# A change to a kernel

A Trainium2 kernel in raw Bass. Each change is traced through the code before it is run; then its result is given, and at the end why.

## The inputs

From the reference program:

~~~python
kernel_name = 'mk_seq_postln_d1_jaxref_r2_db3043'
_drawn_inputs = setup_inputs
def setup_inputs(seed: int=0):
    np.random.seed(seed)
    _w = jnp.asarray
    def _L0_attn_setup():
        import jax, jax.numpy as jnp
        import numpy as np
        import math
        D_MODEL = 512
        NHEAD = 16
        M = 128
        D_K = D_MODEL // NHEAD
        EPS = 1e-06
        def create_orf(key, d_k, m):
            k1, k2 = jax.random.split(key)
            n_blocks = math.ceil(m / d_k)
            blocks = jax.random.normal(k1, (n_blocks, d_k, d_k), dtype=jnp.float32)
            q, _ = jnp.linalg.qr(blocks)
            scale = jnp.linalg.norm(jax.random.normal(k2, (m, d_k), dtype=jnp.float32), axis=1)
            return scale[:, None] * q.reshape(-1, d_k)[:m]
        def feature_map(x, orf):
            m, d_k = orf.shape
            proj = x @ orf.T / d_k ** 0.25
            norm = jnp.sum(x * x, axis=-1, keepdims=True) / (2.0 * math.sqrt(d_k))
            return (jnp.exp(proj - norm) + EPS) / math.sqrt(m)
        key = jax.random.key(seed)
        ks = jax.random.split(key, 10)
        s = 1.0 / math.sqrt(D_MODEL)
        inp = {'x': jax.random.normal(ks[0], (4, 2048, D_MODEL), dtype=jnp.float32)}
        names = ['q', 'k', 'v', 'o']
        for i, n in enumerate(names):
            inp[f'W{n}'] = jax.random.uniform(ks[1 + 2 * i], (D_MODEL, D_MODEL), dtype=jnp.float32, minval=-s, maxval=s)
            inp[f'b{n}'] = jax.random.uniform(ks[2 + 2 * i], (D_MODEL,), dtype=jnp.float32, minval=-s, maxval=s)
        inp['orf'] = create_orf(ks[9], D_K, M)
        return inp
    _L0_attn_in = _L0_attn_setup()
    def _L0_ffn_setup():
        import jax, jax.numpy as jnp
        import numpy as np
        EPS = 1e-05
        @jax.custom_vjp
        def ste_quantize(w):
            scale = jnp.maximum(jnp.mean(jnp.abs(w)), EPS)
            return jnp.clip(jnp.round(w / scale), -1.0, 1.0)
        def _ste_fwd(w):
            return (ste_quantize(w), None)
        def _ste_bwd(_, g):
            return (g,)
        ste_quantize.defvjp(_ste_fwd, _ste_bwd)
        key = jax.random.key(seed)
        k1, k2 = jax.random.split(key)
        x = jax.random.normal(k1, (8, 4096, 512), dtype=jnp.float32)
        weight = jax.random.normal(k2, (512, 512), dtype=jnp.float32) * 0.02
        return {'x': x, 'weight': weight}
    _L0_ffn_in = _L0_ffn_setup()
    _d = {'L0_attn_x': _L0_attn_in['x'], 'L0_attn_Wq': _L0_attn_in['Wq'], 'L0_attn_bq': _L0_attn_in['bq'], 'L0_attn_Wk': _L0_attn_in['Wk'], 'L0_attn_bk': _L0_attn_in['bk'], 'L0_attn_Wv': _L0_attn_in['Wv'], 'L0_attn_bv': _L0_attn_in['bv'], 'L0_attn_Wo': _L0_attn_in['Wo'], 'L0_attn_bo': _L0_attn_in['bo'], 'L0_attn_orf': _L0_attn_in['orf'], 'L0_ffn_weight': _L0_ffn_in['weight']}
    _x0 = _d['L0_attn_x']
    _d['L0_attn_x'] = jax.random.normal(jax.random.fold_in(jax.random.key(seed), 1), (8, 1024, 512), dtype=_x0.dtype)
    del _x0
    return _d
def setup_inputs(seed=0):
    import zlib
    import numpy as np
    out = dict(_drawn_inputs(seed))
    spreads = {}
    factors = {}
    for name, (base, spread) in spreads.items():
        noise = np.random.default_rng([zlib.crc32(name.encode()), seed]).standard_normal(out[name].shape)
        drawn = base * np.exp(spread * noise) if base else spread * noise
        out[name] = jnp.asarray(drawn.astype(out[name].dtype))
    for name, factor in factors.items():
        out[name] = (out[name] * factor).astype(out[name].dtype)
    return out
~~~

## The kernel

This version passes the check below. Parts that the changes do not touch are left out, as marked.

~~~python
import math
from contextlib import ExitStack
import concourse.bass as bass
from concourse import mybir
F32, F32R = mybir.dt.float32, mybir.dt.float32r
ACT, ALU = mybir.ActivationFunctionType, mybir.AluOpType
B, L, D, H, DH, M = 8, 1024, 512, 16, 32, 128
P = 128
KT = D // P
TT = L // P
HG = 4
NG = H // HG
NU = 2 * NG
HALF = L // 2
EPS, LN_EPS, W_EPS = 1e-6, 1e-5, 1e-5
C_EXP = DH ** -0.25
A_SQ = math.sqrt(1.0 / (2.0 * math.sqrt(DH)) / C_EXP)
QK = 3 * DH + 2
WARM = 24
KK = 2 * DH + 4
def is_key(u):
    return u % 2 == 0
def unit_stages(b, u):
    g = u // 2
    def later(k):
        n = NU * b + u + k
        return (n // NU, n % NU) if n < NU * B else None
    def project(unit, h, part):
        return [("P", *unit, h, part)] if unit else []
    def take(kind, unit, h):
        return [(kind, *unit, h)] if unit else []
    def f(*tiles):
        return [("F", b, u, n) for n in tiles]
    def xt(*tiles):
        return [("XT", b + 1, t) for t in tiles] if b + 1 < B else []
# ... lines 36 to 39 left out
    lift = [("LIFT", *two), ("NL", *two)] if two else []
    if is_key(u):
        st = [[("ST", b - 1, t)] if u == 0 and b else [] for t in (TT - 2, TT - 1)]
        half = [("G", b, g, r) for r in range(4)]
# ... lines 44 to 55 left out
    kv = [("G", b, g, r) for r in range(4, 8)]
    if u < NU - 1:
        seq = p[0] + f(0, 1)
        if u == 1 and b == 0:
            seq += [("WS", 0)]
        if b + 1 == B and u == NU - 3:
            seq += p[1] + s0 + l0 + kv + f(2, 3) + p[2] + f(4, 5) + s1 + q0 + [("KVT", b, g)] + f(6, 7) + l1 + [("GG", b, g, 0)] + q1 + norm + lift
            seq += [("GG", b, g, 1), ("R", b, g, 0)] + [("LR", b, t) for t in range(4)]
        elif u < NU - 3:
            seq += kv + f(2, 3) + p[1] + [("KVT", b, g)] + s0 + l0 + f(4, 5) + p[2] + f(6, 7) + s1 + q0 + [("GG", b, g, 0)]
            seq += l1 + p[3] + [("R", b, g, 0), ("GG", b, g, 1)] + q1 + norm + lift
        else:
# ... lines 68 to 70 left out
            seq += [("LR", b, t) for t in range(4)]
        seq += [("R", b, g, 1)] if b + 1 < B or u < NU - 3 else []
        if u == 1 and b == 0:
            seq += [("WF", 0, 0)]
# ... lines 75 to 89 left out
def last_output_stages(b):
    def o(t, *chunks):
        return [("OK", b, t, k) for k in chunks or range(KT)]
    g = NG - 1
    seq = o(3) + [("AG", b, k, 1) for k in range(3)] + [("R", b, g, 1, 0), ("AG", b, g, 1, 0), ("YT", b, 0), ("LN", b, 3), ("Y", b, 1)]
    seq += [("A", b, 5)] + o(4, 0, 1, 2) + [("YT", b, 1), ("FF", b, 0), ("R", b, g, 1, 1), ("AG", b, g, 1, 1), ("Y", b, 2)]
    seq += [("A", b, 6), ("A", b, 7)]
    for t in range(4, TT):
        seq += o(t, 3) + [("LN", b, t)] + (o(t + 1, 0, 1, 2) if t + 1 < TT else []) + [("YT", b, t - 2), ("ST", b, t - 4), ("Y", b, t - 1), ("FF", b, t - 3)]
    seq += [("YT", b, TT - 2), ("ST", b, TT - 4), ("Y", b, TT - 1), ("FF", b, TT - 3), ("YT", b, TT - 1), ("FF", b, TT - 2)]
    return seq + [("ST", b, TT - 3), ("FF", b, TT - 1), ("ST", b, TT - 2), ("ST", b, TT - 1)]
def output_stages(b):
# ... lines 102 to 104 left out
    def v(t):
        return [("V", b + 1, t)]
    seq = [("O", b, 0), ("LN", b, 0), ("A", b, 2), ("R", b, NG - 1, 1, 0), ("O", b, 1), ("LN", b, 1), ("Y", b, 0), ("A", b, 3)]
    seq += [("O", b, 2), ("YT", b, 0), ("LN", b, 2), ("Y", b, 1)] + v(1) + [("FF", b, 0), ("YT", b, 1)]
    for t in range(3, TT):
        seq += ([("A", b, t + 1)] if t + 1 < TT else []) + [("O", b, t), ("LN", b, t), ("Y", b, t - 1), ("ST", b, t - 3)]
        seq += [("FF", b, t - 2)] + v(t - 1) + [("YT", b, t - 1)]
        if t == 3:
            seq += [("R", b, NG - 1, 1, 1)]
        if t == 4:
            seq += [("Q", b + 1, 1, 1), ("N", b + 1, 1)]
    seq += [("Y", b, TT - 1)] + v(TT - 1) + [("FF", b, TT - 2), ("ST", b, TT - 3), ("YT", b, TT - 1)]
    return seq + [("P", b + 1, 2, 0, 0), ("P", b + 1, 2, 0, 1), ("LIFT", b + 1, 1), ("FF", b, TT - 1), ("NL", b + 1, 1)]
def projected(u, h):
    return [("P", 0, u, h, 0), ("P", 0, u, h, 1), ("S", 0, u, h), ("L", 0, u, h), ("Q", 0, u, h)]
def first(kind, *tiles):
    return [(kind, 0, t) for t in tiles]
PROLOGUE = [("W", 0, 0, 0), ("W", 0, 0, 1)] + first("XT", 0) + [("W", 0, 0, 2), ("W", 0, 0, 3)] + first("LW", 1)
# ... lines 123 to 128 left out
SCHEDULE = list(PROLOGUE)
for _b in range(B):
    for _u in range(NU):
        SCHEDULE += unit_stages(_b, _u)
    SCHEDULE += output_stages(_b)
RING = {"V": (0, 1), "P": (0, 1), "O": (0, 1), "FF": (0, 1), "F": (2, 3, 4), "YT": (2, 3, 4)}
def ring(stage):
    if stage[0] == "OK":
        return (0, 1) if stage[2] < 2 else (0, 1, 2, 3, 4)
    if stage[0] in ("YT", "FF") and stage[1] + 1 == B:
        return (0, 1, 2, 3, 4)
    return RING.get(stage[0])
# ... lines 141 to 162 left out
def attention_kernel(nc, x, xt, wq, wk, wv, wo, wff, bias, bo, orf, out):
# ... lines 164 to 167 left out
    with ctx:
        def sb(name, shape, dt=F32):
            return ctx.enter_context(nc.sbuf_tensor(name, shape, dt))
        def sem(name):
            return ctx.enter_context(nc.semaphore(name))
        WH = {w: sb(f"W{w}_hi", [P, KT, D], F32R) for w in "qkvo"}
        WL = {w: sb(f"W{w}_lo", [P, KT, D], F32R) for w in "qkvo"}
        WT3 = sb("W_ternary", [P, KT, D], F32R)
        XH, XL = sb("x_hi", [P, KT, L], F32R), sb("x_lo", [P, KT, L], F32R)
        VA = sb("values_then_attention", [P, TT, D])
        ST = sb("stacks", [P, 2, 4 * L], F32R)
        EH, EL = sb("unit_hi", [P, 2, L], F32R), sb("unit_lo", [P, 2, L], F32R)
        SQ = sb("squares", [P, L])
        FE = sb("features", [P, 8, HG, M + 1])
        XR = sb("rows", [P, 4, D])
        BO = sb("out_bias", [P, D])
        ident = sb("ident", [P, P])
        WQS = sb("orf_query", [P, HG, M], F32R)
        MA = sb("orf_key_a", [P, 2 * M], F32R)
        MB = sb("orf_key_b", [P, 2, 2 * M], F32R)
        ones = sb("ones", [P, P])
        KVS = sb("kv_ksum", [P, 2, 2 * P])
        KVT = sb("kv_ksum_t", [P, 2 * P])
        TQ, NT = sb("squares_turned", [P, HALF]), sb("norms_turned", [P, DH])
        NN = sb("norm_rows", [P, 2, 2, DH], F32R)
        DR = sb("den", [P, 2, HALF])
        DT = sb("dens_turned", [P, 16 * (DH + 2)])
        cols = sb("cols", [P, 128])
        def col(a, n=1):
            return cols[:, a:a + n]
        BC, ABC, BVC = col(0, NU), col(NU, NU), col(2 * NU, KT)
        EPSL, EXPO, EV = col(21), col(22), col(23)
        NSUM = col(96, DH)
        SC, HS, NHS = col(25), col(26), col(27)
        RSUM, CC, WSUM = col(28, 2 * NG), col(36, 2 * NG), col(44, KT)
# ... lines 203 to 205 left out
        def ln(kind, t, a, n=1):
            return stats[:, kind, t % 4, a:a + n]
        PS = [ctx.enter_context(nc.psum_tensor(f"ps{i}", [P, 512], F32)) for i in range(8)]
        ND, DN = PS[5:7], PS[7]
        class Signal:
            def __init__(self, name, per, credit=0, step=1):
                self.sem, self.per, self.credit, self.step = sem(name), per, credit, step
            def nth(self, batch, k):
                return (self.credit + k + batch * self.per) * self.step
        t_v, t_p = Signal("v_done", TT), Signal("p_done", 2 * NU)
        t_kvt = Signal("kvt_done", NG, 1)
        t_f, t_g, t_gg = Signal("f_done", 8 * NU, 9), Signal("g_done", 8 * NG), Signal("gg_done", 2 * NG, 1)
        t_o, t_yt, t_ff = Signal("o_done", TT), Signal("yt_done", TT), Signal("ff_done", TT, 1)
        a_xhi, a_v, a_p = Signal("x_hi_ready", TT), Signal("v_ready", TT), Signal("unit_hi_sq_ready", 4 * NU)
        a_exp, a_kc = Signal("features_ready", 8 * NU), Signal("kv_copied", 3 * NG)
        a_c = Signal("eps_sums_ready", 2 * NG)
        a_ahi = Signal("a_hi_ready", TT)
        a_y, a_yhi, a_out = Signal("y_ready", TT), Signal("y_hi_ready", TT), Signal("out_ready", TT)
        v_xlo, v_plo, v_n = Signal("x_lo_ready", 4, 4), Signal("unit_lo_ready", 2 * NU), Signal("norms_ready", 3 * NU, 2)
        v_sq, v_ns = Signal("squares_read", 2 * NU, 2), Signal("squares_summed", 2 * NU, 2)
        v_ks = Signal("features_added", 7 * NG)
        v_kvc = Signal("kv_ready", NG)
        v_dt, v_dr = Signal("den_turned", 2 * NG, 1), Signal("den_steps", 2 * 2 * NG)
        v_rc, v_a = Signal("reciprocal_ready", 2 * NG, 0, 2), Signal("attention_ready", 2 * NG, 2, 2)
        v_alo, v_ylo = Signal("a_lo_ready", TT, TT), Signal("y_lo_ready", TT, 2)
        v_ln = [Signal("ln1_steps", 3 * TT, 1), Signal("ln2_steps", 3 * TT, 4)]
        g_xlo = Signal("x_lo_ready_pool", 4)
        g_xb = Signal("x_plus_bias_ready", TT)
        a_ghi, v_glo = Signal("group_hi_ready", 0), Signal("group_lo_ready", 0)
        groups = [stage[2:] for stage in SCHEDULE if stage[0] == "AG"]
        g_ln = [Signal("ln1_scale_ready", 3 * TT), Signal("ln2_scale_ready", 3 * TT)]
        d_xl = [Signal(f"x_loaded{t}", 1, 0, 16) for t in range(TT)]
        d_xr = [Signal(f"rows_loaded{t}", 1, 0, 16) for t in range(TT)]
        d_st = [Signal(f"rows_stored{s}", TT // 4, 1, 16) for s in range(4)]
        def x_split(b, t):
            if b == 0:
                return v_xlo.sem, t + 1
            return (v_xlo.sem, v_xlo.nth(b, t + 1)) if t < 4 else (g_xlo.sem, g_xlo.nth(b - 1, t - 3))
        KEY_LIFTS, QUERY_LIFTS = 10, 12
        lifted = [Signal("keys_lifted", NG * KEY_LIFTS, 1, 16), Signal("queries_lifted", NG * QUERY_LIFTS, 1, 16)]
        KEY_NORMS, QUERY_NORMS = 4, 2
        n_lifted = [Signal("norms_lifted_even", NG * KEY_NORMS, 0, 16), Signal("norms_lifted_odd", NG * QUERY_NORMS, 0, 16)]
        def unit_lifted(eng, b, u):
            sig, count = lifted[u % 2], (KEY_LIFTS if is_key(u) else QUERY_LIFTS) * (u // 2 + 1)
            eng.wait_ge(sig.sem, sig.nth(b, count))
        def norms_lifted(eng, b, u):
            sig = n_lifted[u % 2]
            if b or u >= 0:
                eng.wait_ge(sig.sem, sig.nth(b, (KEY_NORMS if is_key(u) else QUERY_NORMS) * (u // 2 + 1)))
        s_ld, s_k, s_act, s_pool = (sem(n) for n in ("setup_loaded", "setup_consts", "setup_w_hi", "setup_ones"))
        s_wlo, s_chain, s_cols, s_orf = (sem(n) for n in ("setup_w_lo", "setup_chain", "setup_columns", "setup_orf"))
        s_bvo, s_bo, s_abs, s_sum, s_scale, s_tern = (sem(n) for n in (
            "setup_bias_product", "setup_bias", "setup_w_abs", "setup_w_sum", "setup_w_scale", "setup_ternary"))
        s_pin, s_bld, s_ones = sem("carries_a_wait"), sem("setup_bo_loaded"), sem("setup_ones_written")
        s_wv = [sem(f"setup_wv{k}") for k in range(KT)]
        s_w = [sem(f"setup_w_{w}") for w in "kqof"]
        staged_a = FE[:, 0:4].rearrange("p a h m -> p (a h m)")[:, 0:KT * D].rearrange("p (k o) -> p k o", k=KT)
        raw = {"v": staged_a, "k": XR[:, :, :], "q": staged_a, "o": XR[:, :, :]}
        raw_ff = XR[:, :, :]
        orf_t = DR[:, 1, 0:P]
        bv_rep = DR[:, 0, :]
        rounded = WT3[:, 0, 0:M]
        masks = KVS[:, 0:2, :].rearrange("p a (b m) -> p (a b) m", m=M)
        def x_stage(b, t):
            flat = XR[:, t % 4, :] if b else VA[:, t, :]
            return flat.rearrange("p (k c) -> p k c", k=KT)
        def normed(b, t):
            return XR[:, t % 4, :] if b + 1 < B else VA[:, t, :]
        last_hi, last_lo = (X[:, :, :].rearrange("p k (s d) -> p (k s) d", d=D) for X in (XH, XL))
        def group_tokens(g, at):
            t0, n = (4 * at[0], 4) if len(at) == 1 else (4 * at[0] + 2 * at[1], 2)
            return slice(t0, t0 + n), slice(P * g, P * (g + 1))
        def turned_rows(b, t):
            if b + 1 < B:
                return ST[:, 1, 2048:2560], ST[:, 1, 2560:3072]
            return last_hi[:, t, :], last_lo[:, t, :]
        def x_rows(t):
            return XR[:, t, :].rearrange("p (a m) -> p a m", a=HG) if t < 4 else FE[:, t - 4, :, 0:M]
        def old_bank(stage):
            kind, b, k = stage[:3]
            if kind == "V":
                return a_v, a_v.nth(b, k + 1)
            if kind == "P":
                return v_plo, v_plo.nth(b, 2 * k + stage[3] + 1)
            if kind in ("O", "OK"):
                return v_ln[0], v_ln[0].nth(b, 3 * k + 1)
            if kind == "FF":
                return v_ln[1], v_ln[1].nth(b, 3 * k + 1)
            if kind == "F":
                return a_exp, a_exp.nth(b, 8 * k + stage[3] + 1)
            return v_ylo, v_ylo.nth(b, k + 1)
        BANKING = bank_uses(SCHEDULE)
        def steps():
            for stage, (bank, old) in zip(SCHEDULE, BANKING):
                ps = None if bank is None else PS[bank]
                yield stage[0], stage[1], stage[2:], ps, old
        block = ctx.enter_context(nc.Block())
        @block.sync
        def _(sp):
            def by_chunk(w):
                return w.rearrange("p (k o) -> p k o", k=KT)
            def load_x(b, t):
                sp.dma_start(x_stage(b, t), xt_tiles[b, t]).then_inc(d_xl[t].sem, 16)
            for k in range(KT):
                sp.dma_start(raw["v"][:, k, :], by_chunk(wv)[:, k, :]).then_inc(s_wv[k], 16)
                if k == 0:
                    load_x(0, 0)
            for t in range(1, 4):
                load_x(0, t)
            sp.dma_start(raw["k"], by_chunk(wk)).then_inc(s_w[0], 16)
            for t in range(4, TT):
                load_x(0, t)
            sp.dma_start(BO[:, :], bo.unsqueeze(0).broadcast_to([P, D])).then_inc(s_bld, 16)
            for sig in lifted:
                sp.sem_inc(sig.sem, sig.credit * sig.step)
            def wait(semaphore, value):
                sp.wait_ge(semaphore, value)
                sp.sem_inc(s_pin, 1)
            def load_rows(b, t):
                sp.dma_start(x_rows(t), x_tiles[b, t].rearrange("p (a m) -> p a m", a=HG)).then_inc(d_xr[t].sem, 16)
            for kind, b, at, _, _ in steps():
                if kind == "LW":
                    n = at[0]
                    if n < 3:
                        wait(s_wlo, 4 * n)
                    else:
                        wait(s_wlo, 16)
                        wait(s_bvo, 1)
                    dst, src = ((raw["q"], wq), (raw["o"], wo), (raw_ff, wff))[n - 1]
                    sp.dma_start(dst, by_chunk(src)).then_inc(s_w[n], 16)
                elif kind == "LX":
                    t = at[0]
                    if t < 4:
                        wait(d_st[t].sem, d_st[t].nth(b - 1, 0))
                        if b == 1:
                            wait(s_tern, KT)
                    else:
                        wait(*x_split(b, t - 4))
                    load_x(b, t)
                elif kind == "LR":
                    t = at[0]
                    if t >= 4:
                        wait(t_gg.sem, t_gg.nth(b, 2 * NG))
                    elif b + 1 < B:
                        wait(*x_split(b + 1, t + 4))
                    else:
                        wait(d_st[t].sem, d_st[t].nth(b, 0))
                    load_rows(b, t)
                elif kind == "LIFT":
                    u = at[0]
                    slot = ST[:, u % 2, :].bitcast(F32)
                    hi, lo, sig = EH[:, u % 2, :].bitcast(F32), EL[:, u % 2, :].bitcast(F32), lifted[u % 2]
                    wait(t_f.sem, t_f.nth(b, 8 * (u - 1)))
                    wait(a_p.sem, a_p.nth(b, 4 * u + 3))
                    if u == 1:
                        wait(v_plo.sem, v_plo.nth(b, 2 * u + 2))
                        for h in (3, 0, 1, 2):
                            if h == 0:
                                wait(t_o.sem, t_o.nth(b, 0))
                            elif h == 2:
                                wait(t_ff.sem, t_ff.nth(b, 0))
                            c = slice(L * h, L * (h + 1))
                            for r, src in ((0, hi), (2 * DH, hi), (DH, lo)):
                                sp.dma_start(slot[r:r + DH, c], src[DH * h:DH * (h + 1), :]).then_inc(sig.sem, 16)
                        continue
                    for h in range(HG):
                        src = hi[DH * h:DH * (h + 1), :]
                        if is_key(u):
                            r, c = 2 * DH * (h % 2), L * (h // 2)
                            sp.dma_start(slot[r:r + DH, c:c + L], src).then_inc(sig.sem, 16)
                        else:
                            sp.dma_start(slot[0:DH, L * h:L * (h + 1)], src).then_inc(sig.sem, 16)
                            sp.dma_start(slot[2 * DH:3 * DH, L * h:L * (h + 1)], src).then_inc(sig.sem, 16)
                    if is_key(u):
                        for p in range(2):
                            sp.dma_start(slot[0:2 * DH, L * (2 + p):L * (3 + p)],
                                         hi[2 * DH * p:2 * DH * (p + 1), :]).then_inc(sig.sem, 16)
                    wait(v_plo.sem, v_plo.nth(b, 2 * u + 2))
                    for h in range(HG):
                        r, c = (2 * DH * (h % 2) + DH, L * (h // 2)) if is_key(u) else (DH, L * h)
                        sp.dma_start(slot[r:r + DH, c:c + L], lo[DH * h:DH * (h + 1), :]).then_inc(sig.sem, 16)
        @block.gpsimd
        def _(pool):
            filled = [1]
            def fill_where(t, base, pattern, cm, fill):
                pool.wait_ge(s_k, filled[0])
                filled[0] += 1
                nc.gpsimd.affine_select(out=t, in_=t, compare_op=ALU.not_equal, fill=fill, base=base,
                                        pattern=pattern, channel_multiplier=cm).then_inc(s_k, 1)
            nc.gpsimd.memset(ones[:, :], 1.0).then_inc(s_ones, 1)
            nc.gpsimd.memset(ident[:, :], 0.0)
            nc.gpsimd.memset(KVS[:, 0:2, :], 0.0)
            nc.gpsimd.memset(EXPO, -0.5)
            nc.gpsimd.memset(EPSL, EPS * L)
            for t in (WQS, MA, MB):
                last = nc.gpsimd.memset(t[:].bitcast(F32), 0.0)
            last.then_inc(s_k, 1)
            fill_where(ident[:, :], 0, [[-1, P]], 1, 1.0)
            k_rows = masks[2 * DH:KK].rearrange("p (a b) m -> p a b m", a=2)
            fill_where(k_rows, 0, [[0, 2], [-1, 2], [0, M]], 1, -1.0)
            fill_where(k_rows, -2, [[0, 2], [-1, 2], [0, M]], 1, -1.0)
            nc.gpsimd.memset(masks[3 * DH:QK], -1.0).then_inc(s_k, 1)
            pool.wait_ge(s_wlo, 12)
            nc.gpsimd.memset(FE[:, :, :, M:M + 1], 1.0).then_inc(s_pool, 1)
            def layer_scale(k, b, t):
                sig, n = g_ln[k], 3 * t
                pool.wait_ge(v_ln[k].sem, v_ln[k].nth(b, 3 * t + 3))
                nc.gpsimd.tensor_scalar(ln(k, t, 8), ln(k, t, 7), LN_EPS, None, ALU.add).then_inc(sig.sem, 1)
                pool.wait_ge(sig.sem, sig.nth(b, n + 1))
                nc.gpsimd.tensor_tensor(ln(k, t, 10), ln(k, t, 8), EXPO, ALU.pow).then_inc(sig.sem, 1)
                pool.wait_ge(sig.sem, sig.nth(b, n + 2))
                nc.gpsimd.tensor_scalar(ln(k, t, 11), ln(k, t, 6), ln(k, t, 10), -1.0, ALU.mult, ALU.mult).then_inc(sig.sem, 1)
            def wait(semaphore, value):
                pool.wait_ge(semaphore, value)
                pool.sem_inc(s_pin, 1)
            def lift_norms(b, u):
                slot = ST[:, u % 2, :].bitcast(F32)
                wait(t_f.sem, t_f.nth(b, 8 * (u - 1)))
                if u == 1:
                    wait(t_ff.sem, t_ff.nth(b, 0))
                wait(v_n.sem, v_n.nth(b, 3 * u + 3))
                for part in range(2):
                    if is_key(u):
                        for p in range(2):
                            row, c = 2 * DH + 2 * part, L * (2 + p)
                            pool.dma_start(slot[row:row + 2, c:c + L].rearrange("o (t c) -> o t c", c=DH),
                                           NN[2 * DH * p:2 * DH * (p + 1), u % 2, part, :].bitcast(F32))\
                                .then_inc(n_lifted[0].sem, 16)
                    else:
                        row = 3 * DH + part
                        pool.dma_start(slot[row:row + 1, :].rearrange("o (t c) -> o t c", c=DH),
                                       NN[:, u % 2, part, :].bitcast(F32)).then_inc(n_lifted[1].sem, 16)
            for kind, b, at, _, _ in steps():
# ... lines 439 to 441 left out
                elif kind == "XT" and b and t >= 4:
                    c = slice(P * t, P * (t + 1))
                    pool.wait_ge(a_xhi.sem, a_xhi.nth(b, t + 1))
                    nc.gpsimd.tensor_tensor(XL[:, :, c], x_stage(b, t), XH[:, :, c].bitcast(F32),
                                            ALU.subtract).then_inc(g_xlo.sem, 1)
                elif kind == "A":
                    pool.wait_ge(d_xr[t].sem, d_xr[t].nth(b, 1))
                    if b + 1 == B and t < 2:
                        pool.wait_ge(v_kvc.sem, v_kvc.nth(b, NG))
                    elif b + 1 == B and t < 4:
                        pool.wait_ge(v_glo.sem, v_glo.nth(0, 5))
                    if b == 0 and t == 0:
                        pool.wait_ge(s_bo, 1)
                    nc.gpsimd.tensor_tensor(x_rows(t), x_rows(t), BO[:, :].rearrange("p (a m) -> p a m", a=HG), ALU.add).then_inc(g_xb.sem, 1)
                elif kind == "LN":
                    layer_scale(0, b, t)
# ... lines 458 to 460 left out
        def _(act):
            for sig in d_st:
                act.sem_inc(sig.sem, sig.credit * sig.step)
            act.dma_start(BC, bias[:, 0:NU]).then_inc(s_ld, 16)
            act.dma_start(BVC, bias[:, NU:NU + KT]).then_inc(s_ld, 16)
            act.dma_start(orf_t, orf).then_inc(s_ld, 16)
            def split_hi(b, t):
                act.wait_ge(v_a.sem, v_a.nth(b, 6 + t // 4) + t % 4 // 2 + 1)
                if t < 2:
                    act.wait_ge(t_f.sem, t_f.nth(b, 8 * NU))
                else:
                    act.wait_ge(t_o.sem, t_o.nth(b, t - 1))
                nc.scalar.activation(ST[:, 1, D * (t % 2):D * (t % 2 + 1)], VA[:, t, :], ACT.Copy).then_inc(a_ahi.sem, 1)
            def apply_norm(k, b, t):
                act.wait_ge(g_ln[k].sem, g_ln[k].nth(b, 3 * t + 3))
                row = normed(b, t)
                nc.scalar.activation(row, row, ACT.Identity, scale=ln(k, t, 10), bias=ln(k, t, 11))\
                    .then_inc((a_y, a_out)[k].sem, 1)
            for kind, b, at, ps, _ in steps():
# ... lines 480 to 491 left out
                elif kind == "XT":
                    act.wait_ge(d_xl[u].sem, d_xl[u].nth(b, 1))
                    if b:
                        act.wait_ge(t_p.sem, t_p.nth(b - 1, 2 * NU - 1 + u // 4))
                    nc.scalar.activation(XH[:, :, P * u:P * (u + 1)], x_stage(b, u), ACT.Copy).then_inc(a_xhi.sem, 1)
                elif kind == "V":
# ... lines 498 to 500 left out
                elif kind == "S":
                    h, half = at[1], slice(HALF * at[1], HALF * (at[1] + 1))
                    if b == 0 and u == 0 and h == 0:
                        act.wait_ge(s_cols, 1)
# ... lines 505 to 511 left out
                elif kind == "F":
# ... lines 513 to 517 left out
                    if u == 0:
                        act.wait_ge(t_gg.sem, t_gg.nth(b, 0))
                    elif is_key(v):
                        act.wait_ge(t_g.sem, t_g.nth(b, 4 * v + r + 1))
                        act.wait_ge(v_ks.sem, v_ks.nth(b, 7 * (v // 2) + max(r, 1)))
                    else:
                        act.wait_ge(t_gg.sem, t_gg.nth(b, v - 1 + r // 4 + 1))
                    nc.scalar.activation(FE[:, n % 8, :, 0:M], ps[:, :].rearrange("p (a m) -> p a m", a=HG),
                                         ACT.Exp, scale=C_EXP).then_inc(a_exp.sem, 1)
                elif kind == "G" and at[1] == 7:
# ... lines 528 to 546 left out
                elif kind == "AG":
                    tiles, c = group_tokens(u, at[1:])
                    if len(at) == 2:
                        act.wait_ge(v_a.sem, v_a.nth(b, 2 * u + at[1] + 1))
                        act.wait_ge(t_p.sem, t_p.nth(b, 2 * NU))
                    else:
                        act.wait_ge(v_a.sem, v_a.nth(b, 2 * u + at[1]) + at[2] + 1)
                    nc.scalar.activation(last_hi[:, tiles, c], VA[:, tiles, c], ACT.Copy).then_inc(a_ghi.sem, 1)
                elif kind == "Y":
                    apply_norm(0, b, u)
                elif kind == "YT":
                    act.wait_ge(t_yt.sem, t_yt.nth(b, u + 1))
                    nc.scalar.activation(turned_rows(b, u)[0], ps[:, :], ACT.Copy).then_inc(a_yhi.sem, 1)
                elif kind == "ST":
                    apply_norm(1, b, u)
                    act.wait_ge(a_out.sem, a_out.nth(b, u + 1))
                    act.dma_start(out_tiles[b, u], normed(b, u)).then_inc(d_st[u % 4].sem, 16)
            for sig in d_st:
                act.wait_ge(sig.sem, sig.nth(B, 0))
        @block.vector
        def _(dve):
            for sig in (v_a, v_alo, v_ylo, v_ln[0], v_ln[1], v_dt, v_sq, v_ns, v_n):
                dve.sem_inc(sig.sem, sig.credit * sig.step)
            chain = [0]
            def link(ins):
                chain[0] += 1
                ins.then_inc(s_chain, 1)
                dve.wait_ge(s_chain, chain[0])
            def constant_columns():
                dve.wait_ge(s_k, 5)
                dve.wait_ge(s_ld, 16 * 3)
                nc.vector.tensor_scalar(ABC, BC, A_SQ, None, ALU.mult)
                for k in range(KT):
                    last = nc.vector.tensor_scalar(bv_rep[:, P * k:P * (k + 1)], ones[:, :], BVC[:, k:k + 1], None, ALU.mult)
                last.then_inc(s_cols, 1)
            def constant_rows():
                wT = orf_t
                for r in range(2):
                    for h in range(HG):
                        nc.vector.tensor_copy(WQS[DH * r:DH * (r + 1), h, :], wT[DH * r:DH * (r + 1), 0:M])
                for r in range(4):
                    a = r // 2
                    nc.vector.tensor_copy(MA[DH * r:DH * (r + 1), M * a:M * (a + 1)], wT[DH * r:DH * (r + 1), 0:M])
                link(nc.vector.tensor_copy(rounded, wT[:, 0:M]))
                for h in range(HG):
                    r = slice(2 * DH, 3 * DH)
                    nc.vector.tensor_tensor(WQS[r, h, :], wT[r, 0:M], rounded[r, :].bitcast(F32), ALU.subtract)
                for p in range(2):
                    for a in range(2):
                        r = slice(DH * a, DH * (a + 1))
                        nc.vector.tensor_tensor(MB[r, p, M * a:M * (a + 1)], wT[r, 0:M], rounded[r, :].bitcast(F32), ALU.subtract)
                nc.vector.tensor_copy(WQS[3 * DH:QK, :, :], masks[3 * DH:QK])
                last = nc.vector.tensor_copy(MB[2 * DH:KK, :, :].rearrange("p a (b m) -> p (a b) m", b=2), masks[2 * DH:KK])
                last.then_inc(s_orf, 1)
            def weight_scale():
                dve.wait_ge(s_sum, 1)
                link(nc.vector.reduce_sum(SC, ND[1][:, 0:KT], axis=mybir.AxisListType.X))
                link(nc.vector.tensor_scalar(SC, SC, 1.0 / (D * D), W_EPS, ALU.mult, ALU.max))
                link(nc.vector.tensor_scalar(HS, SC, 0.5, None, ALU.mult))
                nc.vector.tensor_scalar(NHS, SC, -0.5, None, ALU.mult).then_inc(s_scale, 1)
            def ternary(k):
                dve.wait_ge(s_scale, 1)
                link(nc.vector.tensor_scalar(WT3[:, k, :], raw_ff[:, k, :], NHS, None, ALU.is_lt))
                nc.vector.scalar_tensor_tensor(out=WT3[:, k, :], in0=raw_ff[:, k, :], scalar=HS, in1=WT3[:, k, :].bitcast(F32),
                                               op0=ALU.is_gt, op1=ALU.subtract).then_inc(s_tern, 1)
            def layer_stats(k, b, t, source):
                sig, row, n = v_ln[k], normed(b, t), 3 * t
                source().then_inc(sig.sem, 1)
                dve.wait_ge(sig.sem, sig.nth(b, n + 1))
                nc.vector.bn_stats(ln(k, t, 0, 6), row).then_inc(sig.sem, 1)
                dve.wait_ge(sig.sem, sig.nth(b, n + 2))
                dve.sem_inc(s_pin, 1)
                nc.vector.bn_aggr(ln(k, t, 6, 2), ln(k, t, 0, 6)).then_inc(sig.sem, 1)
            def add_features(b, g, r):
                if r == 0:
                    return
                dve.wait_ge(a_exp.sem, a_exp.nth(b, 16 * g + r + 1))
                total = DR[:, 0, :].rearrange("p (a m) -> p a m", a=HG)
                if r == 1:
                    dve.wait_ge(v_a.sem, v_a.nth(b, max(2 * g - 1, 0)))
                    ins = nc.vector.tensor_tensor(total, FE[:, 0, :, 0:M], FE[:, 1, :, 0:M], ALU.add)
                else:
                    dve.wait_ge(v_ks.sem, v_ks.nth(b, 7 * g + r - 1))
                    ins = nc.vector.tensor_tensor(total, total, FE[:, r, :, 0:M], ALU.add)
                ins.then_inc(v_ks.sem, 1)
            def split_lo(b, t):
                dve.wait_ge(a_ahi.sem, a_ahi.nth(b, t + 1))
                nc.vector.tensor_tensor(ST[:, 1, 1024 + D * (t % 2):1024 + D * (t % 2 + 1)], VA[:, t, :],
                                        ST[:, 1, D * (t % 2):D * (t % 2 + 1)].bitcast(F32), ALU.subtract).then_inc(v_alo.sem, 1)
            for kind, b, at, ps, _ in steps():
# ... lines 637 to 653 left out
                elif kind == "XT" and (b == 0 or u < 4):
                    dve.wait_ge(a_xhi.sem, a_xhi.nth(b, u + 1))
                    c = slice(P * u, P * (u + 1))
                    nc.vector.tensor_tensor(XL[:, :, c], x_stage(b, u), XH[:, :, c].bitcast(F32),
                                            ALU.subtract).then_inc(v_xlo.sem, 1)
                elif kind == "L":
                    h, half = at[1], slice(HALF * at[1], HALF * (at[1] + 1))
                    dve.wait_ge(a_p.sem, a_p.nth(b, 2 * (2 * u + h) + 2))
                    if h == 0:
                        unit_lifted(dve, b, u - 2)
                    nc.vector.scalar_tensor_tensor(out=EL[:, u % 2, half], in0=ps[:, :], scalar=BC[:, u:u + 1],
                                                   in1=EH[:, u % 2, half].bitcast(F32), op0=ALU.add,
                                                   op1=ALU.subtract).then_inc(v_plo.sem, 1)
                elif kind == "Q":
                    h, half = at[1], slice(HALF * at[1], HALF * (at[1] + 1))
                    n = 2 * u + h
                    dve.wait_ge(a_p.sem, a_p.nth(b, 2 * n + 2))
# ... lines 671 to 687 left out
                elif kind == "KVT":
                    dve.wait_ge(t_kvt.sem, t_kvt.nth(b, u + 1))
                    nc.vector.tensor_copy(KVS[:, u % 2, :], DN[:, 0:2 * P]).then_inc(v_kvc.sem, 1)
                elif kind == "F" and is_key(u):
                    add_features(b, u // 2, at[1])
                elif kind == "GG":
# ... lines 694 to 703 left out
                elif kind == "R":
# ... lines 705 to 708 left out
                    den = DR[:, h, P * t0:P * t1]
                    n = HG * (t1 - t0)
                    of_tokens = by_token[h][:, HG * t0:HG * t1].unsqueeze(2).broadcast_to([P, n, DH])
                    nc.vector.transpose(den.rearrange("p (a c) -> p a c", c=DH), of_tokens).then_inc(v_rc.sem, len(parts))
                    dve.wait_ge(v_rc.sem, v_rc.nth(b, 2 * g + h) + parts[-1] + 1)
# ... lines 714 to 725 left out
                elif kind == "LN":
# ... lines 727 to 732 left out
                    layer_stats(0, b, u, lambda: nc.vector.tensor_tensor(
                        normed(b, u).rearrange("p (a m) -> p a m", a=HG), ps[:, :].rearrange("p (a m) -> p a m", a=HG),
                        x_rows(u), ALU.add))
                elif kind == "YT":
                    dve.wait_ge(a_yhi.sem, a_yhi.nth(b, u + 1))
                    hi, lo = turned_rows(b, u)
                    nc.vector.tensor_tensor(lo, ps[:, :], hi.bitcast(F32), ALU.subtract).then_inc(v_ylo.sem, 1)
                elif kind == "FF":
                    dve.wait_ge(t_ff.sem, t_ff.nth(b, u + 1))
# ... lines 742 to 747 left out
        def _(pe):
# ... lines 749 to 754 left out
            def products(out, terms):
                for n, (a, b) in enumerate(terms):
                    last = mm(out, a, b, start=(n == 0), stop=(n == len(terms) - 1))
                return last
            for kind, b, at, ps, old in steps():
# ... lines 760 to 772 left out
                elif kind == "V":
                    c = slice(P * u, P * (u + 1))
                    pe.wait_ge(*x_split(b, u))
                    for k in range(KT):
# ... lines 777 to 782 left out
                elif kind == "P":
                    w, g, h, part = "kq"[u % 2], u // 2, at[1], at[2]
                    o, c = slice(P * g, P * (g + 1)), slice(HALF * h, HALF * (h + 1))
                    if u == 0 and part == 0:
                        pe.wait_ge(*x_split(b, 4 * h + 3))
# ... lines 788 to 795 left out
                elif kind == "F":
                    r = at[1]
                    if r == 0:
# ... lines 799 to 801 left out
                        norms_lifted(pe, b, u)
                    slot = ST[:, u % 2, :]
                    if is_key(u):
                        for p in range(2):
                            at_a, at_b = L * p + P * r, L * (2 + p) + P * r
                            last = products(ps[:, 256 * p:256 * (p + 1)], [(slot[:, at_a:at_a + P], MA[:, :]),
                                                                          (slot[0:KK, at_b:at_b + P], MB[0:KK, p, :])])
                    else:
                        h, half = r % 4, r // 4
                        c = L * h + HALF * half
                        last = mm(ps[:, :], WQS[0:QK, h, :], slot[0:QK, c:c + HALF], start=True, stop=True)
                    last.then_inc(t_f.sem, 1)
                elif kind == "G":
# ... lines 815 to 820 left out
                    if r == 0:
                        pe.wait_ge(v_a.sem, v_a.nth(b, max(2 * u - 1, 0)))
                    for h in range(HG):
                        rows = slice(DH * h, DH * (h + 1))
                        last = mm(kv[rows, 0:M + 1], VA[:, r, P * u + DH * h:P * u + DH * (h + 1)], FE[:, r, h, :],
                                  start=(r == 0), stop=(r == 7), tile_position=(0, DH * h), skip_group_check=True)
                    if r == 7:
                        pe.wait_ge(v_ks.sem, v_ks.nth(b, 7 * u + 7))
                        for h in range(HG):
                            rows = slice(DH * h, DH * (h + 1))
                            last = mm(kv[rows, 2 * M:3 * M], ones[:, 0:DH], DR[:, 0, M * h:M * (h + 1)],
                                      start=False, stop=True, tile_position=(0, DH * h), skip_group_check=True)
                    last.then_inc(t_g.sem, 1)
# ... lines 834 to 840 left out
                elif kind == "GG":
# ... lines 842 to 850 left out
                    for bank, c in ((DN, P), (ND[half], 0)):
                        for h in range(HG):
                            last = mm(bank[DH * h:DH * (h + 1), :], KVS[:, g % 2, c + DH * h:c + DH * (h + 1)],
                                      FE[:, HG * half + h, :, 0:M], start=True, stop=True, tile_position=(0, DH * h))
                    last.then_inc(t_gg.sem, 1)
                elif kind == "O":
# ... lines 857 to 865 left out
                elif kind == "OK":
                    k = at[1]
                    part = (k, u // 4) if k < NG - 1 else (k, u // 4, u % 4 // 2)
                    pe.wait_ge(v_glo.sem, v_glo.nth(0, groups.index(part) + 1))
                    a_hi, a_lo = (X[:, u, P * k:P * (k + 1)] for X in (last_hi, last_lo))
# ... lines 871 to 880 left out
                elif kind == "FF":
                    if b == 0 and u == 0:
                        pe.wait_ge(s_tern, KT)
                    pe.wait_ge(v_ylo.sem, v_ylo.nth(b, u + 1))
                    hi, lo = turned_rows(b, u)
                    terms = [(part[:, P * k:P * (k + 1)], WT3[:, k, :]) for k in range(KT) for part in (hi, lo)]
                    products(ps[:, :], terms).then_inc(t_ff.sem, 1)
def kernel(**inputs):
# ... lines 889 to 892 left out
    def given(name):
        return _np.ascontiguousarray(inputs["L0_" + name])
    def weight(name):
        return _np.ascontiguousarray(given(name).T.reshape(KT, P, D).transpose(1, 0, 2)).reshape(P, KT * D)
    def columns(name):
        return given(name).reshape(KT, P).T
    x = given("attn_x")
    xt = x.reshape(B, TT, P, KT, P).transpose(0, 1, 4, 3, 2).reshape(B, TT, P, KT * P)
    bias = _np.zeros((P, NU + KT), _np.float32)
    bias[:, 0:NU:2], bias[:, 1:NU:2], bias[:, NU:] = columns("attn_bk"), columns("attn_bq"), columns("attn_bv")
    laid_out = {"x": x, "x_t": xt, "Wq_t": weight("attn_Wq"), "Wk_t": weight("attn_Wk"), "Wv_t": weight("attn_Wv"),
                "Wo_t": weight("attn_Wo"), "ffn_t": weight("ffn_weight"), "bias_columns": bias, "bo": given("attn_bo"),
                "orf_t": _np.tile(given("attn_orf").T, (4, 1))}
    nc = _bacc.Bacc("TRN2", target_bir_lowering=False, num_devices=1, dynamic_dma_scratch_size=4096)
    arrays, args = {}, []
    for name, a in laid_out.items():
        a = _np.ascontiguousarray(a)
        arrays["in_" + name] = a
        args.append(nc.dram_tensor("in_" + name, a.shape, _mybir.dt.from_np(a.dtype), kind="ExternalInput").ap())
    args.append(nc.dram_tensor("out_0", (B, L, D), _mybir.dt.float32, kind="ExternalOutput").ap())
# ... lines 913 to 916 left out
~~~

## The check

Each version is built for the chip and then run in the instruction-level simulator with its race detector on. The run must end, and the outputs must be finite and agree with the reference within bounds. A version can fail by a data race, a semaphore race, a deadlock, NaN or inf, wrong values, a read of memory that it has not written, or a refusal by the build. The simulator fills memory that was never written with NaN and refuses most reads of bytes that still belong to an earlier tile.

## Change 1, to the kernel above

~~~diff
--- before.py
+++ after.py
@@ -241,7 +241,7 @@
             if b == 0:
                 return v_xlo.sem, t + 1
             return (v_xlo.sem, v_xlo.nth(b, t + 1)) if t < 4 else (g_xlo.sem, g_xlo.nth(b - 1, t - 3))
-        KEY_LIFTS, QUERY_LIFTS = 10, 12
+        KEY_LIFTS, QUERY_LIFTS = 6, 12
         lifted = [Signal("keys_lifted", NG * KEY_LIFTS, 1, 16), Signal("queries_lifted", NG * QUERY_LIFTS, 1, 16)]
         KEY_NORMS, QUERY_NORMS = 4, 2
         n_lifted = [Signal("norms_lifted_even", NG * KEY_NORMS, 0, 16), Signal("norms_lifted_odd", NG * QUERY_NORMS, 0, 16)]
@@ -368,22 +368,23 @@
                             for r, src in ((0, hi), (2 * DH, hi), (DH, lo)):
                                 sp.dma_start(slot[r:r + DH, c], src[DH * h:DH * (h + 1), :]).then_inc(sig.sem, 16)
                         continue
+                    if is_key(u):
+                        pairs = [(p, slice(2 * DH * p, 2 * DH * (p + 1))) for p in range(2)]
+                        for first_col in (0, 2 * L):
+                            for p, rows in pairs:
+                                c = first_col + L * p
+                                sp.dma_start(slot[0:2 * DH, c:c + L], hi[rows, :]).then_inc(sig.sem, 16)
+                        wait(v_plo.sem, v_plo.nth(b, 2 * u + 2))
+                        for p, rows in pairs:
+                            sp.dma_start(slot[2 * DH:4 * DH, L * p:L * (p + 1)], lo[rows, :]).then_inc(sig.sem, 16)
+                        continue
                     for h in range(HG):
                         src = hi[DH * h:DH * (h + 1), :]
-                        if is_key(u):
-                            r, c = 2 * DH * (h % 2), L * (h // 2)
-                            sp.dma_start(slot[r:r + DH, c:c + L], src).then_inc(sig.sem, 16)
-                        else:
-                            sp.dma_start(slot[0:DH, L * h:L * (h + 1)], src).then_inc(sig.sem, 16)
-                            sp.dma_start(slot[2 * DH:3 * DH, L * h:L * (h + 1)], src).then_inc(sig.sem, 16)
-                    if is_key(u):
-                        for p in range(2):
-                            sp.dma_start(slot[0:2 * DH, L * (2 + p):L * (3 + p)],
-                                         hi[2 * DH * p:2 * DH * (p + 1), :]).then_inc(sig.sem, 16)
+                        sp.dma_start(slot[0:DH, L * h:L * (h + 1)], src).then_inc(sig.sem, 16)
+                        sp.dma_start(slot[2 * DH:3 * DH, L * h:L * (h + 1)], src).then_inc(sig.sem, 16)
                     wait(v_plo.sem, v_plo.nth(b, 2 * u + 2))
                     for h in range(HG):
-                        r, c = (2 * DH * (h % 2) + DH, L * (h // 2)) if is_key(u) else (DH, L * h)
-                        sp.dma_start(slot[r:r + DH, c:c + L], lo[DH * h:DH * (h + 1), :]).then_inc(sig.sem, 16)
+                        sp.dma_start(slot[DH:2 * DH, L * h:L * (h + 1)], lo[DH * h:DH * (h + 1), :]).then_inc(sig.sem, 16)
         @block.gpsimd
         def _(pool):
             filled = [1]
@@ -585,7 +586,7 @@
                     for h in range(HG):
                         nc.vector.tensor_copy(WQS[DH * r:DH * (r + 1), h, :], wT[DH * r:DH * (r + 1), 0:M])
                 for r in range(4):
-                    a = r // 2
+                    a = r % 2
                     nc.vector.tensor_copy(MA[DH * r:DH * (r + 1), M * a:M * (a + 1)], wT[DH * r:DH * (r + 1), 0:M])
                 link(nc.vector.tensor_copy(rounded, wT[:, 0:M]))
                 for h in range(HG):
~~~

### Trace

1. The hunks in order.
 - `KEY_LIFTS` goes from 10 to 6. It sets the period of `keys_lifted` (`NG * KEY_LIFTS`) and the counts in `unit_lifted`.
 - In the sync `LIFT` branch, key units now issue six DMAs into `slot = ST[:, u % 2, :]`: hi pairs at columns 0, L, 2L, 3L on rows 0:64, then lo pairs at rows 64:128, columns 0 and L. The old per-head key code goes, and the query code stays without its conditionals.
 - In `constant_rows`, the block of `MA` for row group r becomes `a = r % 2` instead of `r // 2`.

2. Old layout of a key slot. For h=0..3, hi of head h went to rows `2*DH*(h%2)`, columns `L*(h//2)`. So pair p=0 held rows 0:32 hi h0, 32:64 lo h0, 64:96 hi h1, 96:128 lo h1. `MA` with a = r//2 put wT in rows 0:64 for columns 0:128 (head even) and rows 64:128 for columns 128:256 (head odd). The product gave (hi+lo) times orf for both heads.

3. New layout. For p=0, `hi[0:64]` lands on rows 0:64: rows 0:32 hi h0, 32:64 hi h1. `lo[0:64]` lands on rows 64:128: 64:96 lo h0, 96:128 lo h1. With a = r%2, row groups 0 and 2 feed columns 0:128, groups 1 and 3 feed columns 128:256. Columns 0:128 get hi h0 + lo h0, and columns 128:256 get hi h1 + lo h1. For p=1 the source rows are 64:128 and heads are h2, h3 in columns L:2L. The values agree with the old sum, apart from summation order. `MA` is zeroed first by gpsimd: `for t in (WQS, MA, MB)`, and `constant_columns` waits `s_k` at 5. The other blocks stay zero.

4. `MB` is read with `slot[0:KK, at_b:...]`, at_b = L*(2+p) + P*r. Rows 0:64 there hold hi of pair p, as before: with `first_col = 2 * L`, c = 2L + Lp, source `hi[rows]`. `MB[r, p, M*a...]` for r = DH*a is unchanged and matches hi h(2p), h(2p+1). Rows 64:68 carry the norms from the pool DMAs, at row `2*DH + 2*part`, columns `L*(2+p)`. The new lo DMAs write rows 64:128 only in columns 0:2L, so they do not meet the norm rows.

5. Shapes and coverage. Each new DMA is [64, 1024] to [64, 1024]; the source is `EH[:, u%2, :].bitcast(F32)` for hi and `EL[:, u%2, :].bitcast(F32)` for lo, `slot` is bitcast to F32 too, so there is no cast. The destination partition range runs through dim 0 only. Bounds: the last column is 3L+L = 4L = 4096, the slot width. Rows 64:128 in columns 0:2L are covered by lo for both p, so F's full-row read `slot[:, at_a:at_a+P]` finds 128 written rows. Descriptor counts are small against the 65,535 limit.

6. Number of increments. A key unit now issues 2*2 + 2 = 6 DMAs, each +16. `KEY_LIFTS` is 6. Old: 4 + 2 + 4 = 10, which agreed. Does u == 1 use the key count? Its branch is nested under `if u == 1`, an odd unit, signal `lifted[1]`, 4*3 = 12 = `QUERY_LIFTS`. Every other query unit issues 8 + 4 = 12. Per batch keys give 4 units * 6 = 24 = `NG * KEY_LIFTS`, and `nth(b, 6*(g+1))` = (1 + 6(g+1) + 24b)*16.

7. Credit. `Signal("keys_lifted", ..., 1, 16)` has credit 1, set by `sp.sem_inc(sig.sem, sig.credit * sig.step)` = 16. What uses it? `unit_lifted(dve, b, u - 2)` at b=0, u=0: u-2 = -2, -2//2+1 = 0, giving 16, met by the credit. At b=1, u=0: (1+0+24)*16 = 400, the total after batch 0 (16+24*16 = 400). At b=1, u=2, count 6: 496, after unit 0 of batch 1. Other uses of the lifted counts in left-out lines go presumably through `unit_lifted`; whether a hard 10 stands there cannot be told.

8. Could a wait be met by mixed DMAs? A wait for unit g's six asks for the sum of all six plus all earlier ones. Could a later key unit's DMAs add before the earlier ones land? The LIFT for u first waits `t_f.nth(b, 8*(u-1))`, with credit 9: value 9 + 8u - 8 = 8u+1. The initial credit's place lies in left-out lines, but the count says F stages of unit u-2 are complete, since without the credit 8(u-1) counts units 0..u-2. F of unit u-2 starts only after its lifts landed, by the wait in the left-out lines that precede `norms_lifted`. This is independent of the DMA number.

9. WAR on the slot. The new DMAs overwrite slot u%2, last read by F of u-2, ordered by that same `t_f` wait before any of the six. For u=0, b≥1 the wait is `t_f.nth(b, -8)`, through unit NU-2 of the preceding batch, the same slot. Slot 1 has other users (`turned_rows`, `split_hi`), but keys have u%2 = 0, so slot 0 alone. In slot 0 nothing else printed writes.

10. RAW on the sources. hi is read after `a_p.nth(b, 4*u + 3)`. Does 4u+3 cover both halves of EH? Per unit four increments of `unit_hi_sq_ready`; the L step for h=1 waits `2*(2u+1)+2` = 4u+4, and Q for h waits 2n+2. The S order per half is in left-out lines, but it is hi then square: third increment is hi of half 1. Old hi reads took the same full [.., 0:L] range after the same wait, and the set of bytes read is identical. lo is read after `v_plo` at 2u+2, both L halves, before the lo DMAs issue. The wait precedes both lo DMAs in the new loop, and the sync queue waits before issuing.

11. WAR on EH and EL: `unit_lifted(dve, b, u-2)` in L guards EL; all six readers of unit u-2 are in the count. The S guard for EH is left out. If it uses a smaller literal count tied to the order of hi DMAs, it would not be visible; the helper takes only unit arguments.

12. `MA` writes: r=1 copies `wT[32:64]` to `MA[32:64, 128:256]`, r=2 copies `wT[64:96]` to `MA[64:96, 0:128]`. The input and output start in the same quadrant. With one tensor input, these copies cannot be the first instruction of the Trainium skill's two-SBUF-input hang, and the change moves only the columns that they write. The orf is tiled four times (`_np.tile(..., (4, 1))`), so every group holds the same rows. The copies round to F32R as before; `s_orf` is incremented by a later DVE instruction and the number of instructions is unchanged.

13. Does the orf residual still match? `MB` multiplies hi by (wT - rounded), one time per head, so the total is hi*rounded + lo*rounded + hi*residual. Nothing doubles, and the query path keeps `WQS` and its stack: rows 0:32 hi, 32:64 lo, 64:96 hi.

14. Python details: `continue` in the key branch skips only the rest of the LIFT body, as u==1 did, inside the `elif`; the closing query loop is the last code of that branch. `rows` and `c` shadow no outer name needed on sync.

15. Weighing: layout, `MA` and the count moved together. The riskiest access is F's read of `slot[:, at_a:at_a+P]` with the regrouped rows, closed by `a = r % 2` and by six DMAs against `KEY_LIFTS = 6`. The remaining risk is a literal count in unseen lines. The forecast is a pass.

Verdict before the run: it passes the check (chance of passing: 93 in 100).

### Result

The version passed the check. It also gave the right result on a Trainium2 chip.

## Why change 1 passed

A near version was refused by the build:

~~~text
AssertionError: Cannot rearrange SBTensorHandle or PSumTensorHandle across different partitions
  line 909, in kernel: attention_kernel(nc, *args)
  line 303, in attention_kernel: @block.sync
  line 375, in _: sp.dma_start(by_head(slot[0:2 * DH, 0:2 * L]), hi).then_inc(sig.sem, 16)
  line 308, in by_head: return rows.rearrange("r (h c) -> h r c", c=L)
~~~

From that version to this one (the hunks that bear on the fault; one other is left out):

~~~diff
--- before.py
+++ after.py
@@ -305,6 +305,4 @@
             def by_chunk(w):
                 return w.rearrange("p (k o) -> p k o", k=KT)
-            def by_head(rows):
-                return rows.rearrange("r (h c) -> h r c", c=L)
             def load_x(b, t):
                 sp.dma_start(x_stage(b, t), xt_tiles[b, t]).then_inc(d_xl[t].sem, 16)
@@ -362,23 +360,30 @@
                     if u == 1:
                         wait(v_plo.sem, v_plo.nth(b, 2 * u + 2))
-                        for n, heads in ((1, slice(3, 4)), (2, slice(0, 2)), (3, slice(2, 3))):
-                            if n == 2:
+                        for h in (3, 0, 1, 2):
+                            if h == 0:
                                 wait(t_o.sem, t_o.nth(b, 0))
-                            elif n == 3:
+                            elif h == 2:
                                 wait(t_ff.sem, t_ff.nth(b, 0))
-                            c = slice(L * heads.start, L * heads.stop)
-                            rows = slice(DH * heads.start, DH * heads.stop)
+                            c = slice(L * h, L * (h + 1))
                             for r, src in ((0, hi), (2 * DH, hi), (DH, lo)):
-                                sp.dma_start(by_head(slot[r:r + DH, c]), src[rows, :]).then_inc(sig.sem, 16)
+                                sp.dma_start(slot[r:r + DH, c], src[DH * h:DH * (h + 1), :]).then_inc(sig.sem, 16)
                         continue
                     if is_key(u):
-                        sp.dma_start(by_head(slot[0:2 * DH, 0:2 * L]), hi).then_inc(sig.sem, 16)
-                        sp.dma_start(by_head(slot[0:2 * DH, 2 * L:4 * L]), hi).then_inc(sig.sem, 16)
-                    else:
-                        sp.dma_start(by_head(slot[0:DH, :]), hi).then_inc(sig.sem, 16)
-                        sp.dma_start(by_head(slot[2 * DH:3 * DH, :]), hi).then_inc(sig.sem, 16)
+                        pairs = [(p, slice(2 * DH * p, 2 * DH * (p + 1))) for p in range(2)]
+                        for first_col in (0, 2 * L):
+                            for p, rows in pairs:
+                                c = first_col + L * p
+                                sp.dma_start(slot[0:2 * DH, c:c + L], hi[rows, :]).then_inc(sig.sem, 16)
+                        wait(v_plo.sem, v_plo.nth(b, 2 * u + 2))
+                        for p, rows in pairs:
+                            sp.dma_start(slot[2 * DH:4 * DH, L * p:L * (p + 1)], lo[rows, :]).then_inc(sig.sem, 16)
+                        continue
+                    for h in range(HG):
+                        src = hi[DH * h:DH * (h + 1), :]
+                        sp.dma_start(slot[0:DH, L * h:L * (h + 1)], src).then_inc(sig.sem, 16)
+                        sp.dma_start(slot[2 * DH:3 * DH, L * h:L * (h + 1)], src).then_inc(sig.sem, 16)
                     wait(v_plo.sem, v_plo.nth(b, 2 * u + 2))
-                    lo_rows = slot[2 * DH:4 * DH, 0:2 * L] if is_key(u) else slot[DH:2 * DH, :]
-                    sp.dma_start(by_head(lo_rows), lo).then_inc(sig.sem, 16)
+                    for h in range(HG):
+                        sp.dma_start(slot[DH:2 * DH, L * h:L * (h + 1)], lo[DH * h:DH * (h + 1), :]).then_inc(sig.sem, 16)
         @block.gpsimd
         def _(pool):
~~~

The key stack and its constants had to move together. The new lifts put hi of two heads on `slot[0:2 * DH, c:c + L]` and their lo on `slot[2 * DH:4 * DH, ...]`, so row groups 0 and 2 belong to one head and 1 and 3 to the other. `a = r % 2` sends them to the matching 128 columns of `MA`; `r // 2` would have mixed heads. Six lifts (four hi, two lo) equal `KEY_LIFTS` of 6, so `unit_lifted` still waits for every reader of the unit.

The other place to break is the form of the DMA. Each one here takes a plain rectangle, partitions in dim 0 on both sides, one pair at a time. The near version used `by_head`, whose `rows.rearrange("r (h c) -> h r c", c=L)` puts the head, a column index, in front of the partition rows. The message names that line and the call `by_head(slot[0:2 * DH, 0:2 * L])`: "Cannot rearrange ... across different partitions". The deciding rule comes from the message. The Trainium skill's DMA page gives the related chip rule: the partition is taken from dim 0 only. It says that such a pattern, its example being `(k p) f -> p k f`, builds and runs but mis-addresses; here the builder's rearrange refused first. What the near version would do on the chip is not run.

The trace in hindsight. The forecast was right. Steps 3, 5 and 6 decided it: regrouped rows against `a = r % 2`, plain partition ranges in dim 0, and 4 + 2 = 6 lifts against `KEY_LIFTS`. Step 9 is false in "In slot 0 nothing else printed writes": the pool's `lift_norms` writes rows 64:68, columns 2L:4L, of slot 0 for key units, as step 4 itself states; the lo lifts stop at column 2L and the hi lifts at row 64, so no overlap follows. Steps 7, 8, 10 and 11 leaned on left-out lines (other users of the count, F's lift wait, the order of the `a_p` increments, the guard of `EH`); the pass in the simulator and the right result on the chip fit them. The numbers 24, 400 and 496 recount correctly.

To carry over. When DMAs into a stacked operand are merged, check that the row order still matches the constant operand, that the lift count equals the DMAs issued, and that every SBUF access keeps partitions in dim 0 rather than rearranging a free index ahead of them.
